# Tightened stage lags and reordered per-engine stage lists in the in-order edge pipeline, with matching routing splits and bank hand-over constants

A Trainium2 kernel in raw Bass, reviewed for correctness before it was run.

## The reference

~~~python
import numpy as np
import jax
import jax.numpy as jnp
def _softmax(x, axis=-1):
    return jax.nn.softmax(x, axis=axis)
def _gelu(x):
    return jax.nn.gelu(x, approximate=True)
def _silu(x):
    return jax.nn.silu(x)
def _sigmoid(x):
    return jax.nn.sigmoid(x)
def _layernorm(x, axis=-1, eps=1e-05):
    m = jnp.mean(x, axis=axis, keepdims=True)
    v = jnp.var(x, axis=axis, keepdims=True)
    return (x - m) / jnp.sqrt(v + eps)
def _scatter_add(tgt, idx, src, axis=0):
    return tgt.at[idx].add(src)
def _segment_sum(src, seg, n):
    return jax.ops.segment_sum(src, seg, n)
kernel_name = 'mk_gnn_ffn_d1_gnn_r32_c3d6ba'
def setup_inputs(seed: int=0):
    np.random.seed(seed)
    _w = jnp.asarray
    def _rec_inputs():
        import jax
        import jax.numpy as jnp
        _gk = jax.random.key(seed)
        x = -0.0006008 + 1.001 * jax.random.normal(jax.random.fold_in(_gk, 1), (3125, 256), jnp.float32)
        _s = jax.random.randint(jax.random.fold_in(_gk, 2), (25000,), 0, 3125, jnp.int32)
        _d = jax.random.randint(jax.random.fold_in(_gk, 3), (25000,), 0, 3125, jnp.int32)
        _loop = jnp.arange(3125, dtype=jnp.int32)
        src = jnp.concatenate([_s, _d, _loop])
        dst = jnp.concatenate([_d, _s, _loop])
        _o = jnp.argsort(dst, stable=True)
        src = src[_o]
        dst = dst[_o]
        edge_attr_64 = 5.96457e-05 + 0.999887 * jax.random.normal(jax.random.fold_in(_gk, 12), (53125, 64), jnp.float32)
        node_vec1 = jax.random.uniform(jax.random.fold_in(_gk, 13), (3125, 1), jnp.float32, 0.0, 0.999943)
        return (x, src, dst, edge_attr_64, node_vec1)
    x, src, dst, edge_attr_64, node_vec1 = _rec_inputs()
    def _L0_gnn_setup():
        import jax, jax.numpy as jnp
        import numpy as np
        N_NODES = 10000
        N_EDGES = 5000
        IN_FEATS = 256
        E_DIMS = 64
        NEG_SLOPE = 0.01
        key = jax.random.key(seed)
        ks = jax.random.split(key, 8)
        h = jax.random.normal(ks[0], (N_NODES, IN_FEATS), dtype=jnp.float32)
        w = jax.random.normal(ks[1], (N_EDGES, E_DIMS), dtype=jnp.float32)
        snorm_n = jax.random.uniform(ks[2], (N_NODES, 1), dtype=jnp.float32)
        edge_src = jax.random.randint(ks[3], (N_EDGES,), 0, N_NODES, dtype=jnp.int64)
        edge_dst = jax.random.randint(ks[4], (N_EDGES,), 0, N_NODES, dtype=jnp.int64)
        W_self = jax.random.normal(ks[5], (IN_FEATS, IN_FEATS), dtype=jnp.float32) * np.sqrt(2.0 / IN_FEATS)
        W_func = jax.random.normal(ks[6], (IN_FEATS, IN_FEATS), dtype=jnp.float32) * np.sqrt(2.0 / IN_FEATS)
        W_att = jax.random.normal(ks[7], (1, 2 * IN_FEATS + E_DIMS), dtype=jnp.float32) * np.sqrt(2.0 / (2 * IN_FEATS + E_DIMS))
        return {'h': h, 'w': w, 'snorm_n': snorm_n, 'edge_src': edge_src, 'edge_dst': edge_dst, 'W_self': W_self, 'W_func': W_func, 'W_att': W_att}
    _L0_gnn_all = _L0_gnn_setup()
    _L0_gnn_in = {k: v for k, v in _L0_gnn_all.items() if k in ('W_self', 'W_func', 'W_att')}
    del _L0_gnn_all
    def _L0_ffn_setup():
        import jax, jax.numpy as jnp
        import numpy as np
        N_EXPERTS = 8
        TOP_K = 2
        key = jax.random.key(seed)
        ks = jax.random.split(key, 5)
        B, T, C, E, H = (8, 64, 256, 8, 682)
        scale = 1.0 / np.sqrt(C)
        return {'x': jax.random.normal(ks[0], (B, T, C), dtype=jnp.float32), 'router_w': jax.random.normal(ks[1], (E, C), dtype=jnp.float32) * scale, 'w1': jax.random.normal(ks[2], (E, H, C), dtype=jnp.float32) * scale, 'w2': jax.random.normal(ks[3], (E, C, H), dtype=jnp.float32) * (1.0 / np.sqrt(H)), 'w3': jax.random.normal(ks[4], (E, H, C), dtype=jnp.float32) * scale}
    _L0_ffn_all = _L0_ffn_setup()
    _L0_ffn_in = {k: v for k, v in _L0_ffn_all.items() if k in ('router_w', 'w1', 'w2', 'w3')}
    del _L0_ffn_all
    return {'x': x, 'src': src, 'dst': dst, 'edge_attr_64': edge_attr_64, 'node_vec1': node_vec1, 'L0_gnn_W_self': _L0_gnn_in['W_self'], 'L0_gnn_W_func': _L0_gnn_in['W_func'], 'L0_gnn_W_att': _L0_gnn_in['W_att'], 'L0_ffn_router_w': _L0_ffn_in['router_w'], 'L0_ffn_w1': _L0_ffn_in['w1'], 'L0_ffn_w2': _L0_ffn_in['w2'], 'L0_ffn_w3': _L0_ffn_in['w3']}
def reference(x, src, dst, edge_attr_64, node_vec1, L0_gnn_W_self, L0_gnn_W_func, L0_gnn_W_att, L0_ffn_router_w, L0_ffn_w1, L0_ffn_w2, L0_ffn_w3):
    import jax
    import jax.numpy as jnp
    def _L0_gnn_ref(h, w, snorm_n, edge_src, edge_dst, W_self, W_func, W_att):
        import jax, jax.numpy as jnp
        import numpy as np
        N_NODES = 10000
        N_EDGES = 5000
        IN_FEATS = 256
        E_DIMS = 64
        NEG_SLOPE = 0.01
        N = h.shape[0]
        h_s = h @ W_self.T
        z = h @ W_func.T
        concat_z = jnp.concatenate([z[edge_src], z[edge_dst], w], axis=-1)
        e = jax.nn.leaky_relu(concat_z @ W_att.T, negative_slope=NEG_SLOPE)[:, 0]
        m = jax.ops.segment_max(e, edge_dst, num_segments=N)
        e_exp = jnp.exp(e - m[edge_dst])
        denom = jax.ops.segment_sum(e_exp, edge_dst, num_segments=N)
        alpha = e_exp / denom[edge_dst]
        agg = jax.ops.segment_sum(alpha[:, None] * z[edge_src], edge_dst, num_segments=N)
        h_new = h_s + agg
        deg = jax.ops.segment_sum(jnp.ones_like(e), edge_dst, num_segments=N)
        h_new = jnp.where(deg[:, None] > 0, h_new, h)
        h_new = jax.nn.relu(h_new)
        return h + h_new
    def _L0_ffn_ref(x, router_w, w1, w2, w3):
        import jax, jax.numpy as jnp
        import numpy as np
        N_EXPERTS = 8
        TOP_K = 2
        B, T, C = x.shape
        flat = x.reshape(-1, C)
        logits = flat @ router_w.T
        probs = jax.nn.softmax(logits, axis=-1)
        topk_probs, topk_idx = jax.lax.top_k(probs, TOP_K)
        topk_probs = topk_probs / (jnp.sum(topk_probs, axis=-1, keepdims=True) + 1e-09)
        onehot = jax.nn.one_hot(topk_idx, N_EXPERTS, dtype=flat.dtype)
        gates = jnp.einsum('nk,nke->ne', topk_probs, onehot)
        h1 = jnp.einsum('nc,ehc->neh', flat, w1)
        h3 = jnp.einsum('nc,ehc->neh', flat, w3)
        h = jax.nn.silu(h1) * h3
        y = jnp.einsum('neh,ech->nec', h, w2)
        out = jnp.einsum('ne,nec->nc', gates, y)
        return out.reshape(B, T, C)
    x = x + _L0_gnn_ref(_layernorm(x, axis=-1), edge_attr_64, node_vec1, src, dst, L0_gnn_W_self, L0_gnn_W_func, L0_gnn_W_att)
    x = x + _L0_ffn_ref(_layernorm(x, axis=-1)[None], L0_ffn_router_w, L0_ffn_w1, L0_ffn_w2, L0_ffn_w3)[0]
    return x
_drawn_inputs = setup_inputs
def setup_inputs(seed=0):
    import zlib
    import numpy as np
    out = dict(_drawn_inputs(seed))
    spreads = {}
    factors = {}
    for name, (base, spread) in spreads.items():
        noise = np.random.default_rng([zlib.crc32(name.encode()), seed]).standard_normal(out[name].shape)
        drawn = base * np.exp(spread * noise) if base else spread * noise
        out[name] = jnp.asarray(drawn.astype(out[name].dtype))
    for name, factor in factors.items():
        out[name] = (out[name] * factor).astype(out[name].dtype)
    return out
~~~

## The kernel before

This version passed the check below.

Parts that the change does not touch are left out, as marked.

~~~python
from contextlib import ExitStack
import concourse.bass as bass
from concourse import mybir
P = 128
N, C, EDGES, EF = 3125, 256, 53125, 64
E, H = 8, 682
TILES = -(-N // P)
NP = TILES * P
G = 512
KG = G // P
LOADS = 8
GROUPS = -(-EDGES // (LOADS * G)) * LOADS
RING = 4
PAIRS = GROUPS * TILES
PAD_DST = TILES * P
AHEAD = 12
BATCH = 4
BC = BATCH * KG
WIN = 40
PAIR = 2 * G
SETTLED = 12
BY_ACT = 2
BEHIND = SETTLED // BATCH + 2
W_RING = 5
W_GROUPS = 4
W_LOADS = GROUPS // W_GROUPS
PARTS = ((0, 16), (16, 40), (40, 72), (72, GROUPS))
PART_AT = (0, 0, 9, 20)
COPY_AT = (0, 7, 18, 29)
PART_LOADS = [(a // W_GROUPS, b // W_GROUPS) for a, b in PARTS]
VECTORS_AT = {**{n + 2: n for n in range(10, 23)}, 30: 23, 31: 24, 32: 25}
X_LOADS = ((0, 1), (1, 2), (3, 4), (7, 6), (13, 6), (19, 6))
BLOCKS = [(a, min(G, NP - a)) for a in range(0, NP, G)]
ZR = C + 2
TR = C + E
X_SLOTS = TILES * C // (KG * ZR)
KC = C // P
HC = [(a, min(P, H - a)) for a in range(0, H, P)]
NH = len(HC)
HA = 3 * P
HB = H - HA
REST = HC[-1][1]
HALF_P = P // 2
HPAD = NH * P
W1_AT, W3_AT, W2_AT = 0, KC * H, 2 * KC * H
WE = W2_AT + NH * C
RAW = 3
PIECES = ((0, 2 * WE // 3), (2 * WE // 3, WE))
CHUNKS = [(i * WE // 8, (i + 1) * WE // 8) for i in range(8)]
SLOTS = (2 * N + E * (P - 1)) // P
DUMP = NP
OUT_ROWS = NP + P
NODE_RING = AHEAD // BATCH
SUM_LAG = 4
SLOPE = 0.01
QE = GROUPS * G // P
EXPERTS_AFTER = (44,)
BUSY_FROM, BUSY_TO = GROUPS - SETTLED - 7, GROUPS - SETTLED + 2
LAST_AT = BATCH * (TILES - 2) + 1
PEEL = GROUPS // AHEAD
SP_PEEL = GROUPS // AHEAD
ROUTES = ((0, 8), (8, 16), (16, TILES))
RB = max(hi - lo for lo, hi in ROUTES)
ROUTE_RING = 2
RANK_AT = 2 * BC
CHUNK = 3
CHUNKS_OF = [-(-2 * (hi - lo) // CHUNK) for lo, hi in ROUTES]
CELLS = E * TILES
HALF_CELLS = CELLS // 2
HALF_ID = 1600
LATE = max(H + 2 * HPAD + 2 * C + C, KC * NP)
EPS = 1e-5
MASKED = -1e30
NO_MAX = -1e26
assert GROUPS <= P and PAIRS % LOADS == 0 and AHEAD % BATCH == 0 and GROUPS % BATCH == 0
assert HALF_CELLS <= P and NP <= 2 * HALF_ID and HALF_ID <= 2048
assert SLOTS % RING == 0 and GROUPS % 2 == 0 and SETTLED % BATCH == 0
def build(nc, x, src, src_batch, dst, dst_by_edge, dst_ends, mark_rows, wt, w_func, w_func_t, w_self_t, att_nodes, att_edge,
          router, experts, out):
    fp32, i32, fp16, fp32r = mybir.dt.float32, mybir.dt.int32, mybir.dt.float16, mybir.dt.float32r
    ALU, ACT, AX = mybir.AluOpType, mybir.ActivationFunctionType, mybir.AxisListType
    ztab = nc.dram_tensor("ztab", [NP, ZR], fp32, kind="Internal").ap()
    marks_tab = nc.dram_tensor("marks_tab", [2, QE + 2, P], fp32, kind="Internal").ap()
    ttab = nc.dram_tensor("ttab", [NP, TR], fp32, kind="Internal").ap()
    with ExitStack() as ctx:
        def sb(name, shape, dt=fp32):
            return ctx.enter_context(nc.sbuf_tensor(name, shape, dt))
        def sem(name):
            return ctx.enter_context(nc.semaphore(name))
        with nc.sbuf_tensor("early", [P, 5, WE], fp32) as early:
# ... lines 91 to 93 left out
        W = sb("W", [P, RAW, WE])
# ... lines 95 to 288 left out
        ps = [ctx.enter_context(nc.psum_tensor(f"bank{b}", [P, 512], fp32)) for b in range(8)]
# ... lines 290 to 385 left out
        with ExitStack() as way:
            def way_sem(name):
                return way.enter_context(nc.semaphore(name))
# ... lines 389 to 411 left out
        with ExitStack() as way:
            def way_sem(name):
                return way.enter_context(nc.semaphore(name))
# ... lines 415 to 434 left out
        block = ctx.enter_context(nc.Block())
        def run(eng, total, ring, peel, stages):
            def turn(r, k):
                for lag, stage in stages:
# ... lines 439 to 506 left out
        def branch(eng, in_order, general):
# ... lines 508 to 511 left out
            with eng.Else():
                in_order()
        def batch(k, r):
            return r * (AHEAD // BATCH) + k // BATCH
        def pair_no(k, r):
            return r * (AHEAD // 2) + k // 2
        def tiled(stage):
            def at_group(t, k, r):
                if t == LAST_AT:
# ... lines 521 to 535 left out
        def _(sp):
# ... lines 537 to 585 left out
            def gates_store():
                early = ROUTES[-1][0]
                gates_out = ttab[:, C:TR].rearrange("(t p) e -> p t e", p=P)
                sp.wait_ge(gates_ready, len(ROUTES) - 1)
                sp.dma_start(gates_out[:, 0:early, :], gates[:, 0:early, :]).then_inc(gates_stored, 16)
                sp.wait_ge(gates_ready, len(ROUTES))
                sp.dma_start(gates_out[:, early:TILES, :], gates[:, early:TILES, :]).then_inc(gates_stored, 16)
            def expert_load(e):
                sp.dma_start(W[:, e, :], experts[e, :, :]).then_inc(experts_in[e % RAW], 16)
            def node_load(j, k, r):
                if at_least(j, NODE_RING):
                    sp.wait_ge(xhn_ready, j - NODE_RING + 1)
# ... lines 598 to 602 left out
            def in_order():
                def src_load(t, k, r):
                    if k % BATCH:
                        return
                    if at_least(t, AHEAD):
                        for i in range(BATCH):
                            sp.wait_ge(z_gathered[k + i], 16 * KG * r)
                        src_of(k // BATCH, batch(k, r))
                    if isinstance(t, int) and t == AHEAD - BATCH:
                        later_vectors(2 * W_RING)
                    if isinstance(t, int) and t in EXPERTS_AFTER:
                        if t == EXPERTS_AFTER[0]:
                            sp.wait_ge(vec_used, W_LOADS)
                        expert_load(EXPERTS_AFTER.index(t))
                def vectors_later(t, k, r):
                    if isinstance(t, int) and t in VECTORS_AT:
                        vectors_load(VECTORS_AT[t])
                def marks_load(t, k, r):
                    if k % BATCH:
                        return
                    b = batch(k, r)
                    slot = k // BATCH
                    if at_least(t, AHEAD):
                        sp.wait_ge(runs_ready, b - AHEAD // BATCH + 1)
                    for i, (of, lo) in enumerate(((0, 0), (0, 1), (1, 2), (1, 1))):
                        sp.dma_start(run_marks[slot][0:BC, i * P:(i + 1) * P],
                                     marks_tab[of, bass.ds(b * BC + lo, BC), :]).then_inc(run_marks_in[slot], 16)
                run(sp, GROUPS, AHEAD, SP_PEEL, [(0, src_load), (0, vectors_later), (0, marks_load),
                                                 (SETTLED + 13, tiled(node_load))])
                sp.wait_ge(sums_added, GROUPS // 2)
                sp.wait_ge(next_added, GROUPS // 2)
                expert_load(1)
                gates_store()
                expert_load(2)
            def general():
                later_vectors(W_LOADS)
                sp.wait_ge(edge_score_ready, len(PARTS))
                def load(n, k, r):
                    g = group(n)
                    if at_least(n, LOADS):
                        sp.wait_ge(load_gathered[k], 16 * KG * r)
                    sp.dma_start(src_in[:, k, :], src[bass.ds(g, 1), :, :].rearrange("g p k -> p (g k)"))\
                        .then_inc(src_dst_loaded[k], 16)
                    if at_least(n, LOADS):
                        sp.wait_ge(masked, n - LOADS + 1)
                    sp.dma_start(dst_in[:, k * G:(k + 1) * G], dst[bass.ds(g, 1), :].to_broadcast([P, G]))\
                        .then_inc(src_dst_loaded[k], 16)
                def loaded(n, k, r):
                    sp.wait_ge(src_dst_loaded[k], 32 * (r + 1))
                    sp.sem_inc(dst_here_now, 1)
                run(sp, PAIRS, LOADS, 2, [(0, load), (2, loaded)])
                sp.wait_ge(stream_over, 1)
                run(sp, TILES, NODE_RING, TILES // NODE_RING, [(0, node_load)])
                for e in range(RAW):
                    expert_load(e)
# ... lines 658 to 762 left out
        def _(act):
# ... lines 764 to 802 left out
            nc.scalar.activation(acc[:, :], zero_rows[:, 0:1].to_broadcast([P, (TILES + 1) * ZR]), ACT.Copy)\
                .then_inc(ones_set, 1)
            def share_of(j, k, r):
                act.wait_ge(den_ready, j + 1)
                if at_least(j, 1):
                    act.wait_ge(aggT_psum, j)
                nc.scalar.activation(share, acc[:, cols(j, ZR, C)], ACT.Copy,
                                     scale=inv_den[:, cols(j, 1)]).then_inc(share_ready, 1)
            def aggT_copy(j, k, r):
                act.wait_ge(aggT_psum, j + 1)
                if at_least(j, 1):
                    act.wait_ge(hs_psum, j)
                nc.scalar.activation(aggT, ps[4][:, C:2 * C], ACT.Copy).then_inc(aggT_ready, 1)
            def idle_of(j, k, r):
                act.wait_ge(den_ready, j + 1)
                act.wait_ge(x_loaded[k], 48 * (r + 1))
                if at_least(j, NODE_RING):
                    act.wait_ge(x2_ready, j - NODE_RING + 1)
                nc.scalar.activation(idle[:, k, :], hn_in[:, k, :], ACT.Copy,
                                     scale=no_edge[:, cols(j, 1)]).then_inc(idle_ready, 1)
            def std2(j, k, r):
                act.wait_ge(stats2_ready, j + 1)
                nc.scalar.activation(norm2[:, k, 0:1], mv2[:, k, 1:2], ACT.Sqrt, bias=eps[:, 0:1])\
                    .then_inc(std2_ready, 1)
            def hn_second(j, k, r):
                act.wait_ge(norm2_ready, j + 1)
                if at_least(j, NODE_RING):
                    act.wait_ge(both_stored[k], 32 * r)
                    act.wait_ge(hn2T_psum, j - NODE_RING + 1)
                nc.scalar.activation(hn[:, k, :], x2[:, k, :], ACT.Identity, bias=norm2[:, k, 2:3],
                                     scale=norm2[:, k, 1:2]).then_inc(hn2_ready, 1)
            def hn2T_copy(j, k, r):
                act.wait_ge(hn2T_psum, j + 1)
                if at_least(j, 1):
                    act.wait_ge(logit_psum, j)
                nc.scalar.activation(hn2T, router_bank(j)[:, 0:C], ACT.Copy).then_inc(hn2T_ready, 1)
            def x2_store(j, k, r):
                act.wait_ge(x2_ready, j + 1)
                act.dma_start(out[cols(j, P), :], x2[:, k, :]).then_inc(both_stored[k], 16)
            def hn2_store(j, k, r):
                act.wait_ge(hn2_ready, j + 1)
                act.dma_start(ttab[cols(j, P), 0:C], hn[:, k, :]).then_inc(both_stored[k], 16)
# ... lines 845 to 857 left out
            def in_order():
                def later_scores(t, k, r):
                    for part in range(1, len(PARTS)):
                        if isinstance(t, int) and t == COPY_AT[part]:
                            scores_copy(part)
                def route(t, k, r):
                    b, i = early_route(t)
                    if i == 1:
                        exp_of(b)
                def back_copy(t, k, r):
                    if k % BATCH:
                        return
                    act.wait_ge(runs_back, batch(k, r) + 1)
                    if at_least(t, BATCH):
                        act.wait_ge(top_ready, batch(k, r))
                    nc.scalar.activation(back_sb, ps[4][:, 0:2 * BC], ACT.Copy).then_inc(back_ready, 1)
                def exps(t, k, r):
                    if k % BATCH:
                        return
                    act.wait_ge(below_ready, batch(k, r) + 1)
                    nc.scalar.activation(prob[:, k * KG:k * KG + BC], below, ACT.Exp).then_inc(prob_ready, 1)
                    act.wait_ge(prob_ready, batch(k, r) + 1)
                    nc.scalar.activation(prob_neg[:, k * KG:k * KG + BC], prob[:, k * KG:k * KG + BC], ACT.Copy,
                                         scale=-1.0).then_inc(neg_ready, 1)
                def distance(t, k, r):
                    for c in range(BY_ACT):
                        last = nc.scalar.activation(dist[:, k % 2, c * P:(c + 1) * P], iota_row[:, :], ACT.Abs,
                                                    bias=dst_at[:, cols(t * KG + c, 1)], scale=-1.0)
                    last.then_inc(dist_ready, 1)
                def spread(t, k, r):
                    act.wait_ge(neg_ready, batch(k, r) + 1)
                    act.wait_ge(dist_ready, t + 1)
                    if at_least(t, 3):
                        act.wait_ge(sums_psum, t - 2)
                    for c in range(BY_ACT):
                        at = k * KG + c
                        last = nc.scalar.activation(prob_hot[:, k % 3, c * P:(c + 1) * P], dist[:, k % 2, c * P:(c + 1) * P],
                                                    ACT.Relu, bias=prob[:, at:at + 1], scale=prob_neg[:, at:at + 1])
                    last.then_inc(hot_prob, 1)
                run(act, GROUPS, AHEAD, PEEL, [(7, exps), (7, spread), (6, back_copy), (6, distance), (0, later_scores),
                                               (SETTLED + 12, tiled(aggT_copy)), (SETTLED + 10, tiled(share_of)),
                                               (SETTLED + 10, tiled(idle_of)), (SETTLED + 16, tiled(std2)),
                                               (SETTLED + 15, tiled(x2_store)), (SETTLED + 18, tiled(hn_second)),
                                               (SETTLED + 20, tiled(hn2T_copy)), (SETTLED + 19, tiled(hn2_store)),
                                               (SETTLED + 22, route)])
                exp_of(len(ROUTES) - 1)
                act.wait_ge(experts_in[0], 16)
                act.wait_ge(sums_psum, GROUPS)
                split_hi(act, 0)
                second_hi()
                keep_tokens()
            def general():
                for part in range(1, len(PARTS)):
                    scores_copy(part)
                def q_copy(s, k, r):
                    if at_least(s, RING):
                        act.wait_ge(scores_psum, s - RING + 1)
                    act.wait_ge(q_of_load, s + 1)
                    nc.scalar.activation(q_step[:, k, :], q[:, cols(s % LOADS, KG)], ACT.Copy).then_inc(q_ready, 1)
                def exps(s, k, r):
                    b = k % 2
                    act.wait_ge(bias_ready, s + 1)
                    if at_least(s, 2):
# ... lines 921 to 979 left out
        def _(pe):
# ... lines 981 to 1052 left out
            def share_T(j, k, r):
# ... lines 1054 to 1058 left out
                last.then_inc(aggT_psum, 1)
            def node_parts(j, k, r):
                pe.wait_ge(x_loaded[k], 48 * (r + 1))
                if at_least(j, 1):
# ... lines 1063 to 1069 left out
                last.then_inc(hs_psum, 1)
            def hn2_T(j, k, r):
                pe.wait_ge(hn2_ready, j + 1)
                if 1 <= j < TILES - 1:
                    pe.wait_ge(logit_ready, j)
                transposed(router_bank(j), hn[:, k, :]).then_inc(hn2T_psum, 1)
            def logits_of(j, k, r):
                pe.wait_ge(hn2T_ready, j + 1)
                for c in range(KC):
# ... lines 1079 to 1094 left out
            def rank_of(b):
# ... lines 1096 to 1104 left out
                last = mm(ranks, ones[:, 0:P], prefix[:, :, 0:n], start=False, stop=True)
                if b == len(ROUTES) - 1:
                    totals = ps[5][:, RANK_AT + RB * E:RANK_AT + (RB + 1) * E]
                    mm(totals, ones[:, 0:P], seen, start=True, stop=False)
                    last = mm(totals, ones[:, 0:P], prefix[:, :, n - 1], start=False, stop=True)
                last.then_inc(rank_psum, 1)
            def tokens_of(b, i):
                pe.wait_ge(onehot_ready, chunk_no(b, i) + 1)
                for q, j, at in chunk(b, i):
                    last = mm(ps[1][0:HALF_CELLS, 0:2 * P], hot_cell[:, at, :], hot_row[:, at, :], start=(b == 0 and q == 0),
                              stop=(b == len(ROUTES) - 1 and q == 2 * (ROUTES[b][1] - ROUTES[b][0]) - 1))
                last.then_inc(token_psum, 1)
            def slots_of():
                pe.wait_ge(pick_ready, 2)
                for h in range(2):
                    last = mm(ps[2][:, 0:SLOTS], kept[0:HALF_CELLS, h, :], pick[0:HALF_CELLS, h, :], start=(h == 0),
                              stop=(h == 1))
                last.then_inc(token_psum, 1)
            def in_order():
                def route(t, k, r):
                    b, i = early_route(t)
                    if BUSY_FROM <= t < BUSY_TO:
                        stay_busy(2)
                    if i == 6:
                        pe.wait_ge(top_ready, min(ROUTES[b][1] + 8, GROUPS // BATCH))
                        rank_of(b)
                    elif b is not None and i >= 9:
                        tokens_of(b, i - 9)
                def later_scores(t, k, r):
                    for part in range(1, len(PARTS)):
                        if isinstance(t, int) and 0 <= t - PART_AT[part] < PART_LOADS[part][1] - PART_LOADS[part][0]:
                            scores_of(PART_LOADS[part][0] + t - PART_AT[part])
                        if isinstance(t, int) and t == COPY_AT[part] + 1:
                            scores_back(part)
                def score_rows_of(t, k, r):
                    if k % BATCH:
                        return
                    at = k * KG
                    pe.wait_ge(e_ready, t + BATCH + 1 if not isinstance(t, int) else min(t + BATCH + 1, GROUPS))
                    if at_least(t, BATCH):
                        pe.wait_ge(runs_ready, batch(k, r))
                    for i, (lo, order) in enumerate(((0, ident), (1, ident), (2, mirror), (1, mirror))):
                        last = mm(ps[0][0:BC, i * P:(i + 1) * P], e_ring[:, at + lo:at + lo + BC], order[:, :],
                                  start=True, stop=True)
                    last.then_inc(rows_psum, 1)
                def runs_T(t, k, r):
                    if k % BATCH:
                        return
                    pe.wait_ge(runs_ready, batch(k, r) + 1)
                    if at_least(t, BATCH):
                        pe.wait_ge(back_ready, batch(k, r))
                    if at_least(t, BEHIND * BATCH):
                        pe.wait_ge(aggT_ready, batch(k, r) - BEHIND + 1)
                    for i in range(2):
                        last = mm(ps[4][:, i * BC:(i + 1) * BC], run_max[0:BC, (2 * i + 1) * P:(2 * i + 2) * P],
                                  ident[0:BC, 0:BC], start=True, stop=True)
                    last.then_inc(runs_back, 1)
                def mirror_back(t, k, r):
                    if k % BATCH:
                        return
                    pe.wait_ge(back_ready, batch(k, r) + 1)
                    for b, (lo, hi) in enumerate(ROUTES[:-1]):
                        if batch(k, r) == hi + 8:
                            pe.wait_ge(choice_ready, 3 * b + 3)
                    mm(ps[5][:, 0:BC], mirror[:, :], back_sb[:, BC:2 * BC], start=True, stop=True).then_inc(mirrored, 1)
                def share_behind(j, k, r):
                    rows_back = j + BEHIND
                    pe.wait_ge(back_ready, min(rows_back, GROUPS // BATCH) if isinstance(j, int) else rows_back)
                    share_T(j, k, r)
                def weighted(t, k, r):
                    u = pair_no(k, r)
                    pe.wait_ge(hot_prob, t + 1)
                    pe.wait_ge(hot_prob_too, t + 1)
                    if k % 2 == 0 and at_least(u, 2):
                        pe.wait_ge(sums_added, u - 1)
                        pe.wait_ge(next_added, u - 1)
                    for c in range(KG):
                        last = mm(ps[2 + k // 2 % 2][:, 0:ZR], prob_hot[:, k % 3, c * P:(c + 1) * P], zg[:, k * KG + c, :],
                                  start=(k % 2 == 0 and c == 0), stop=(k % 2 == 1 and c == KG - 1))
                    last.then_inc(sums_psum, 1)
                run(pe, GROUPS, AHEAD, PEEL, [(4, score_rows_of), (8, weighted), (6, mirror_back),
                                              (SETTLED + 11, tiled(share_behind)), (SETTLED + 13, tiled(node_parts)),
                                              (SETTLED + 19, tiled(hn2_T)), (SETTLED + 21, tiled(logits_of)),
                                              (5, runs_T), (SETTLED + 22, route), (0, later_scores)])
                route_rest(len(ROUTES) - 1)
            def general():
                for part in range(1, len(PARTS)):
                    for n in range(*PART_LOADS[part]):
                        scores_of(n)
                    scores_back(part)
                pe.wait_ge(edge_score_ready, len(PARTS))
                def scores(s, k, r):
                    pe.wait_ge(q_ready, s + 1)
                    if at_least(s, 2):
                        pe.wait_ge(max_done, s - 1)
                    for c in range(KG):
                        last = mm(ps[k % 2][:, c * P:(c + 1) * P], q_step[:, k, c:c + 1].to_broadcast([P, P]),
                                  ident[:, :], start=True, stop=True)
                    last.then_inc(scores_psum, 1)
                def prob_T(s, k, r):
                    b = k % 2
                    pe.wait_ge(probn_ready, s + 1)
                    if at_least(s, 2):
                        pe.wait_ge(probT_ready, s - 1)
                    transposed(ps[2 + b], prob_n[:, b, :], KG).then_inc(probT_psum, 1)
                def weighted(s, k, r):
                    b = k % 2
                    at = once(pe, (s % LOADS) * (KG * ZR))
# ... lines 1213 to 1286 left out
        def _(dve):
# ... lines 1288 to 1392 left out
            def den_of(j, k, r):
# ... lines 1394 to 1398 left out
                v.reciprocal(inv_den[:, cols(j, 1)], den_col[:, cols(j, 1)]).then_inc(den_ready, 1)
            def x_plus_hn(j, k, r):
                dve.wait_ge(x_loaded[k], 48 * (r + 1))
                v.tensor_tensor(x_hn[:, k, :], x_in[:, k, :], hn_in[:, k, :], ALU.add).then_inc(xhn_ready, 1)
            def where_edge(j, k, r):
                dve.wait_ge(hs_psum, j + 1)
                dve.wait_ge(idle_ready, j + 1)
                v.scalar_tensor_tensor(idle[:, k, :], ps[6][:, 0:C], has_edge[:, cols(j, 1)], idle[:, k, :],
                                       ALU.mult, ALU.add).then_inc(or_idle, 1)
            def residual(j, k, r):
                dve.wait_ge(or_idle, j + 1)
                dve.wait_ge(xhn_ready, j + 1)
# ... lines 1411 to 1413 left out
                v.scalar_tensor_tensor(x2[:, k, :], idle[:, k, :], 0.0, x_hn[:, k, :], ALU.max, ALU.add)\
                    .then_inc(x2_ready, 1)
            def stats2(j, k, r):
                dve.wait_ge(x2_ready, j + 1)
                v.bn_stats(st6[:, k, :], x2[:, k, :]).then_inc(bn2_done, 1)
            def mean_var2(j, k, r):
                dve.wait_ge(bn2_done, j + 1)
                held(dve)
                v.bn_aggr(mv2[:, k, :], st6[:, k, :]).then_inc(stats2_ready, 1)
            def inv_std2(j, k, r):
                dve.wait_ge(std2_ready, j + 1)
                v.reciprocal(norm2[:, k, 1:2], norm2[:, k, 0:1]).then_inc(rstd2_ready, 1)
            def neg_mean2(j, k, r):
                dve.wait_ge(rstd2_ready, j + 1)
                v.scalar_tensor_tensor(norm2[:, k, 2:3], mv2[:, k, 0:1], -1.0, norm2[:, k, 1:2], ALU.mult,
                                       ALU.mult).then_inc(norm2_ready, 1)
            def logit_copy(j, k, r):
                dve.wait_ge(logit_psum, j + 1)
                v.tensor_copy(logits[:, cols(j, E)], router_bank(j)[:, C:C + E]).then_inc(logit_ready, 1)
# ... lines 1433 to 1449 left out
            def first_choice(b):
                lo, hi, n, lg, over_e, view = tiles_of(b)
                best = per_tile[:, 0, 0:n]
                dve.wait_ge(logit_ready, hi)
                link(v.tensor_reduce(best, lg, AX.X, ALU.max))
                v.tensor_tensor(view(shift_l), lg, over_e(best), ALU.subtract).then_inc(shifted, 1)
# ... lines 1456 to 1476 left out
            def gates_of(b):
# ... lines 1478 to 1486 left out
                link(v.reciprocal(inv, inv))
                v.tensor_tensor(gates[:, lo:hi, :], view(rest), over_e(inv), ALU.mult).then_inc(gates_ready, 1)
            def ranks_of(b):
                lo, hi, n, lg, over_e, view = tiles_of(b)
# ... lines 1491 to 1554 left out
            def in_order():
                count[0] = links_before
                def route(t, k, r):
                    b, i = early_route(t)
                    if i == 0:
# ... lines 1560 to 1571 left out
                at_window = []
                def later_scores(t, k, r):
                    for part in range(1, len(PARTS)):
                        if isinstance(t, int) and t == COPY_AT[part] + 3:
                            scores_kept(part)
                def runs(t, k, r):
                    if k % BATCH:
                        return
# ... lines 1580 to 1585 left out
                    v.tensor_tensor_scan(run_max[0:BC, :], run_marks[k // BATCH][0:BC, :], ps[0][0:BC, 0:G], MASKED,
                                         ALU.add, ALU.max).then_inc(runs_ready, 1)
                def plus_s1(t, k, r):
                    at_window.append(window(dve, t))
                    dve.wait_ge(z_gathered[k], 16 * KG * (r + 1))
                    v.tensor_tensor(score0[:, k % 2, :], edge_score[:, cols(t, KG)],
                                    zg[:, k * KG:(k + 1) * KG, C], ALU.add).then_inc(with_s1, 1)
                    v.tensor_tensor(hot, near, dst_rel[:, cols(t, KG)].unsqueeze(2).to_broadcast([P, KG, WIN]),
                                    ALU.is_equal).then_inc(hot_ready, 1)
                def s2_at(t, k, r):
                    dve.wait_ge(hot_ready, t + 1)
                    v.tensor_tensor(hot_s2, hot, s2_row[:, bass.ds(at_window.pop(), WIN)].unsqueeze(1)
                                    .to_broadcast([P, KG, WIN]), ALU.mult).then_inc(hot_s2_ready, 1)
                def s2_sum(t, k, r):
                    dve.wait_ge(hot_s2_ready, t + 1)
                    v.tensor_reduce(from_dst[:, k % 2, :], hot_s2, AX.X, ALU.add).then_inc(from_dst_ready, 1)
                def plus_s2(t, k, r):
                    dve.wait_ge(with_s1, t + 1)
                    dve.wait_ge(from_dst_ready, t + 1)
                    v.tensor_tensor(score1[:, k % 2, :], score0[:, k % 2, :], from_dst[:, k % 2, :], ALU.add)\
                        .then_inc(with_both, 1)
                def leaky(t, k, r):
                    dve.wait_ge(with_both, t + 1)
                    places = [(1 + k * KG, 0, KG)]
# ... lines 1610 to 1616 left out
                    last.then_inc(e_ready, 1)
                def largest(t, k, r):
                    if k % BATCH:
                        return
                    b = batch(k, r)
                    dve.wait_ge(back_ready, b + 1)
                    dve.wait_ge(mirrored, b + 1)
                    v.tensor_tensor(seg_max, back_sb[:, 0:BC], ps[5][:, 0:BC], ALU.max).then_inc(top_ready, 1)
                def spread_rest(t, k, r):
                    dve.wait_ge(prob_ready, batch(k, r) + 1)
                    if at_least(t, 3):
                        dve.wait_ge(sums_psum, t - 2)
# ... lines 1629 to 1632 left out
                    last.then_inc(hot_prob_too, 1)
                def shifted_down(t, k, r):
                    if k % BATCH:
                        return
                    dve.wait_ge(top_ready, batch(k, r) + 1)
                    v.tensor_tensor(below, e_ring[:, 1 + k * KG:1 + k * KG + BC], seg_max, ALU.subtract)\
                        .then_inc(below_ready, 1)
                def add_sums(t, k, r):
                    if k % 2 == 0:
                        return
                    u = pair_no(k, r)
                    at = tile_at(dve, t - 1)
                    dve.wait_ge(sums_psum, t + 1)
                    if isinstance(t, int) and t == 1:
                        dve.wait_ge(ones_set, 2)
                    if at_least(u, 1):
                        dve.wait_ge(sums_added, u)
                        dve.wait_ge(next_added, u)
                    for to, of, done in ((at, here_first, sums_added), (at + ZR, here_next, next_added)):
                        v.scalar_tensor_tensor(acc[:, bass.ds(to, ZR)], ps[2 + k // 2 % 2][:, 0:ZR], of[:, cols(t - 1, 1)],
                                               acc[:, bass.ds(to, ZR)], ALU.mult, ALU.add).then_inc(done, 1)
                def settled_den(j, k, r):
                    pairs = j * (BATCH // 2) + SETTLED // 2
                    if isinstance(j, int):
                        pairs = min(pairs, GROUPS // 2)
                    dve.wait_ge(sums_added, pairs)
                    dve.wait_ge(next_added, pairs)
                    den_of(j, k, r)
                run(dve, GROUPS, AHEAD, PEEL, [(5, runs), (7, largest), (0, plus_s1), (7, shifted_down), (9, add_sums),
                                               (0, s2_at), (SETTLED + 9, tiled(settled_den)),
                                               (SETTLED + 14, tiled(where_edge)), (0, s2_sum),
                                               (SETTLED + 13, tiled(x_plus_hn)), (SETTLED + 14, tiled(residual)),
                                               (0, plus_s2), (SETTLED + 15, tiled(stats2)), (SETTLED + 17, tiled(inv_std2)),
                                               (0, leaky), (SETTLED + 15, tiled(mean_var2)),
                                               (SETTLED + 17, tiled(neg_mean2)), (SETTLED + 22, tiled(logit_copy)),
                                               (7, spread_rest), (0, later_scores), (SETTLED + 22, route)])
                v.memset(tick[:, :], 0.0).then_inc(stream_over, 1)
                route_rest(len(ROUTES) - 1)
            def general():
                for part in range(1, len(PARTS)):
                    scores_kept(part)
                dve.wait_ge(ones_set, 2)
                v.memset(scal_by_tile[:, :, 2], NO_MAX).then_inc(scal_set, 1)
                v.tensor_scalar(scal_by_tile[:, :, 1], scal_by_tile[:, :, 0], SLOPE, None, ALU.mult).then_inc(scal_set, 1)
                dve.wait_ge(scal_set, 2)
                def mask_of(s, k, r):
                    dve.wait_ge(dst_here_now, s + 1)
                    v.tensor_scalar(mask[:, k % 2, :], dst_in[:, cols(s % LOADS, G)], node(s),
                                    MASKED, ALU.not_equal, ALU.mult).then_inc(masked, 1)
                def largest(s, k, r):
                    b = k % 2
                    dve.wait_ge(masked, s + 1)
                    dve.wait_ge(scores_psum, s + 1)
                    held(dve)
# ... lines 1687 to 1689 left out
                def with_s2(s, k, r):
                    dve.wait_ge(max_done, s + 1)
                    v.tensor_scalar(small[:, k, 1:2], small[:, k, 0:1], terms(s)[:, 0:1], None, ALU.add)\
                        .then_inc(plus_s2, 1)
                def leaky(s, k, r):
                    dve.wait_ge(plus_s2, s + 1)
                    v.scalar_tensor_tensor(small[:, k, 2:3], small[:, k, 1:2], SLOPE, small[:, k, 1:2], ALU.mult,
                                           ALU.max).then_inc(leaky_done, 1)
# ... lines 1698 to 1724 left out
                dve.wait_ge(acc_done, PAIRS)
                v.memset(tick[:, :], 0.0).then_inc(stream_over, 1)
                run(dve, TILES, NODE_RING, TILES // NODE_RING, [(0, den_of), (0, x_plus_hn), (2, where_edge), (2, residual), (2, stats2),
                                                   (2, mean_var2), (3, inv_std2), (3, neg_mean2), (6, logit_copy)])
# ... lines 1729 to 1796 left out
def kernel(x, src, dst, edge_attr_64, node_vec1, L0_gnn_W_self, L0_gnn_W_func, L0_gnn_W_att,
# ... lines 1798 to 1841 left out
    args = [nc.dram_tensor(k, a.shape, mybir.dt.from_np(a.dtype), kind="ExternalInput").ap()
            for k, a in arrays.items()]
    out = nc.dram_tensor("out_rows", (OUT_ROWS, C), mybir.dt.float32, kind="ExternalOutput").ap()
# ... lines 1845 to 1848 left out
~~~

## The change

The change shortens the software pipeline of the in-order path, so that each node tile reaches its gates and stores several group steps sooner and the drain after the last edge group is shorter. Stage lags on the sync, scalar, tensor and vector engines are cut, and stages within a step are reordered so that each engine meets its inputs about when they are ready. `BEHIND`, the router splits, the busy window and the `hi + 6` hand-over of bank 5 follow the new lags. The sync engine now holds back the later expert loads until `stream_over`.

~~~diff
--- before.py
+++ after.py
@@ -19,9 +19,9 @@
 WIN = 40
 PAIR = 2 * G
 SETTLED = 12
 BY_ACT = 2
-BEHIND = SETTLED // BATCH + 2
+BEHIND = SETTLED // BATCH + 1
 W_RING = 5
 W_GROUPS = 4
 W_LOADS = GROUPS // W_GROUPS
 PARTS = ((0, 16), (16, 40), (40, 72), (72, GROUPS))
@@ -54,13 +54,13 @@
 SUM_LAG = 4
 SLOPE = 0.01
 QE = GROUPS * G // P
 EXPERTS_AFTER = (44,)
-BUSY_FROM, BUSY_TO = GROUPS - SETTLED - 7, GROUPS - SETTLED + 2
+BUSY_FROM, BUSY_TO = GROUPS - SETTLED - 6, GROUPS - SETTLED + 2
 LAST_AT = BATCH * (TILES - 2) + 1
 PEEL = GROUPS // AHEAD
 SP_PEEL = GROUPS // AHEAD
-ROUTES = ((0, 8), (8, 16), (16, TILES))
+ROUTES = ((0, 8), (8, 17), (17, TILES))
 RB = max(hi - lo for lo, hi in ROUTES)
 ROUTE_RING = 2
 RANK_AT = 2 * BC
 CHUNK = 3
@@ -627,11 +627,10 @@
                     for i, (of, lo) in enumerate(((0, 0), (0, 1), (1, 2), (1, 1))):
                         sp.dma_start(run_marks[slot][0:BC, i * P:(i + 1) * P],
                                      marks_tab[of, bass.ds(b * BC + lo, BC), :]).then_inc(run_marks_in[slot], 16)
                 run(sp, GROUPS, AHEAD, SP_PEEL, [(0, src_load), (0, vectors_later), (0, marks_load),
-                                                 (SETTLED + 13, tiled(node_load))])
-                sp.wait_ge(sums_added, GROUPS // 2)
-                sp.wait_ge(next_added, GROUPS // 2)
+                                                 (SETTLED + 6, tiled(node_load))])
+                sp.wait_ge(stream_over, 1)
                 expert_load(1)
                 gates_store()
                 expert_load(2)
             def general():
@@ -893,14 +892,13 @@
                         at = k * KG + c
                         last = nc.scalar.activation(prob_hot[:, k % 3, c * P:(c + 1) * P], dist[:, k % 2, c * P:(c + 1) * P],
                                                     ACT.Relu, bias=prob[:, at:at + 1], scale=prob_neg[:, at:at + 1])
                     last.then_inc(hot_prob, 1)
-                run(act, GROUPS, AHEAD, PEEL, [(7, exps), (7, spread), (6, back_copy), (6, distance), (0, later_scores),
-                                               (SETTLED + 12, tiled(aggT_copy)), (SETTLED + 10, tiled(share_of)),
-                                               (SETTLED + 10, tiled(idle_of)), (SETTLED + 16, tiled(std2)),
-                                               (SETTLED + 15, tiled(x2_store)), (SETTLED + 18, tiled(hn_second)),
-                                               (SETTLED + 20, tiled(hn2T_copy)), (SETTLED + 19, tiled(hn2_store)),
-                                               (SETTLED + 22, route)])
+                run(act, GROUPS, AHEAD, PEEL, [(5, back_copy), (SETTLED + 11, tiled(std2)), (SETTLED + 7, tiled(share_of)),
+                                               (SETTLED + 7, tiled(idle_of)), (6, spread), (SETTLED + 8, tiled(aggT_copy)),
+                                               (SETTLED + 12, tiled(hn2T_copy)), (5, distance), (5, exps),
+                                               (SETTLED + 11, tiled(x2_store)), (SETTLED + 11, tiled(hn_second)),
+                                               (SETTLED + 12, tiled(hn2_store)), (0, later_scores), (SETTLED + 13, route)])
                 exp_of(len(ROUTES) - 1)
                 act.wait_ge(experts_in[0], 16)
                 act.wait_ge(sums_psum, GROUPS)
                 split_hi(act, 0)
@@ -1125,9 +1123,9 @@
                     b, i = early_route(t)
                     if BUSY_FROM <= t < BUSY_TO:
                         stay_busy(2)
                     if i == 6:
-                        pe.wait_ge(top_ready, min(ROUTES[b][1] + 8, GROUPS // BATCH))
+                        pe.wait_ge(top_ready, min(ROUTES[b][1] + 6, GROUPS // BATCH))
                         rank_of(b)
                     elif b is not None and i >= 9:
                         tokens_of(b, i - 9)
                 def later_scores(t, k, r):
@@ -1163,9 +1161,9 @@
                     if k % BATCH:
                         return
                     pe.wait_ge(back_ready, batch(k, r) + 1)
                     for b, (lo, hi) in enumerate(ROUTES[:-1]):
-                        if batch(k, r) == hi + 8:
+                        if batch(k, r) == hi + 6:
                             pe.wait_ge(choice_ready, 3 * b + 3)
                     mm(ps[5][:, 0:BC], mirror[:, :], back_sb[:, BC:2 * BC], start=True, stop=True).then_inc(mirrored, 1)
                 def share_behind(j, k, r):
                     rows_back = j + BEHIND
@@ -1181,12 +1179,12 @@
                     for c in range(KG):
                         last = mm(ps[2 + k // 2 % 2][:, 0:ZR], prob_hot[:, k % 3, c * P:(c + 1) * P], zg[:, k * KG + c, :],
                                   start=(k % 2 == 0 and c == 0), stop=(k % 2 == 1 and c == KG - 1))
                     last.then_inc(sums_psum, 1)
-                run(pe, GROUPS, AHEAD, PEEL, [(4, score_rows_of), (8, weighted), (6, mirror_back),
-                                              (SETTLED + 11, tiled(share_behind)), (SETTLED + 13, tiled(node_parts)),
-                                              (SETTLED + 19, tiled(hn2_T)), (SETTLED + 21, tiled(logits_of)),
-                                              (5, runs_T), (SETTLED + 22, route), (0, later_scores)])
+                run(pe, GROUPS, AHEAD, PEEL, [(4, score_rows_of), (5, mirror_back), (SETTLED + 12, tiled(hn2_T)),
+                                              (6, weighted), (SETTLED + 7, tiled(share_behind)),
+                                              (SETTLED + 9, tiled(node_parts)), (SETTLED + 12, tiled(logits_of)),
+                                              (4, runs_T), (SETTLED + 13, route), (0, later_scores)])
                 route_rest(len(ROUTES) - 1)
             def general():
                 for part in range(1, len(PARTS)):
                     for n in range(*PART_LOADS[part]):
@@ -1657,16 +1655,15 @@
                         pairs = min(pairs, GROUPS // 2)
                     dve.wait_ge(sums_added, pairs)
                     dve.wait_ge(next_added, pairs)
                     den_of(j, k, r)
-                run(dve, GROUPS, AHEAD, PEEL, [(5, runs), (7, largest), (0, plus_s1), (7, shifted_down), (9, add_sums),
-                                               (0, s2_at), (SETTLED + 9, tiled(settled_den)),
-                                               (SETTLED + 14, tiled(where_edge)), (0, s2_sum),
-                                               (SETTLED + 13, tiled(x_plus_hn)), (SETTLED + 14, tiled(residual)),
-                                               (0, plus_s2), (SETTLED + 15, tiled(stats2)), (SETTLED + 17, tiled(inv_std2)),
-                                               (0, leaky), (SETTLED + 15, tiled(mean_var2)),
-                                               (SETTLED + 17, tiled(neg_mean2)), (SETTLED + 22, tiled(logit_copy)),
-                                               (7, spread_rest), (0, later_scores), (SETTLED + 22, route)])
+                run(dve, GROUPS, AHEAD, PEEL, [(6, spread_rest), (SETTLED + 13, tiled(logit_copy)), (0, plus_s1), (4, runs),
+                                               (5, largest), (7, add_sums), (0, s2_at), (5, shifted_down),
+                                               (SETTLED + 6, tiled(settled_den)), (SETTLED + 10, tiled(where_edge)),
+                                               (SETTLED + 11, tiled(inv_std2)), (0, s2_sum), (SETTLED + 8, tiled(x_plus_hn)),
+                                               (SETTLED + 10, tiled(residual)), (SETTLED + 11, tiled(neg_mean2)),
+                                               (0, plus_s2), (SETTLED + 10, tiled(stats2)), (0, leaky),
+                                               (SETTLED + 10, tiled(mean_var2)), (0, later_scores), (SETTLED + 13, route)])
                 v.memset(tick[:, :], 0.0).then_inc(stream_over, 1)
                 route_rest(len(ROUTES) - 1)
             def general():
                 for part in range(1, len(PARTS)):
~~~

## The check

The check is the build for the chip, then a run in the instruction-level simulator with its race detector on. The run must end, and the outputs must be finite and agree with the reference within bounds. The ways it can end:

A. it passes
B. a data race: two accesses to the same memory (SBUF, PSUM or DRAM) that nothing orders, a PSUM bank conflict among them
C. a semaphore race: a wait that different increments can meet, or an increment or clear that is not ordered with a wait and can change what the wait sees
D. deadlock or hang: instructions wait on each other for ever, whether the build finds the cycle, the simulator stops, or the run times out
E. NaN or inf turns up in an output or on the way
F. wrong values: finite, but they differ from the reference by more than the check allows
G. a read of memory that was never written or still holds another tile's data, or an access out of bounds
H. the build refuses the kernel: no space, an operand or instruction that the hardware rules do not allow, or a check of the builder such as low-precision accumulation
I. the chip stops the program with an error

## The review, before the run

**Model.** `run` walks the stage list in the written order (`for lag, stage in stages`), so at step T a stage of lag L handles group T-L. There are 104 groups, 26 batches and 25 tiles. Tile j sits at group 4j, and the last tile at 93.

**Least trusted place: `(4, runs)` on the vector engine.**
- `score_rows_of(4b)` waits `e_ready` for `min(t + BATCH + 1, GROUPS)`, which is 4b+5. `leaky` raises `e_ready` once per group, so this means `leaky(4b+4)` has finished.
- The data needs this wait. The `lo = 2` slice reads `e_ring[:, at+2:at+18]`. Its last column, `at+17`, is the first column of the next group, because `leaky` writes from `1 + k * KG`.
- The clip to `GROUPS` shows there is no spare initial increment. With one, the last batch would not wait for group 103.
- `runs(4b)` scans `ps[0][0:BC, 0:G]`, which those matmuls fill. Its waits are among the lines left out, but it must wait for their `rows_psum` increment.
- Before, `runs` had lag 5, so it ran at step 4b+5, after `leaky(4b+4)` at step 4b+4.
- Now it runs at step 4b+4 as the fourth entry, after `(0, plus_s1)` and well before `(0, s2_at)`, `(0, s2_sum)`, `(0, plus_s2)` and `(0, leaky)`.

**With numbers, at T=4.** The vector engine has run `leaky(0..3)`, so `e_ready` is 4. It issues `plus_s1(4)` and then stops in `runs(0)`, waiting for `rows_psum` to reach 1. The tensor engine's first entry at T=4 is `score_rows_of(0)`, stopped at `e_ready >= 5`. The fifth increment is `leaky(4)`, queued behind `runs(0)` on the same in-order vector queue. Neither engine can move. The scalar engine then stops in `back_copy(0)`, waiting for `runs_back`. No other visible instruction raises either semaphore.

Moving `runs` after `leaky`, or restoring lag 5 with the chain behind it, would break the cycle. The `runs_T`, `back_copy`, `mirror_back` and `largest` lags (4, 5, 5, 5) all assume that `runs` can finish at lag 4.

**Checked and consistent otherwise.**
- Bank 4: `share_behind(j)` at 4j+19 waits for `back_copy(j+3)` at 4j+17. `runs_T(j+4)` at 4j+20 waits for `aggT_ready >= j+1`, raised at 4j+20. `BEHIND = 4` is right.
- `settled_den(j)` at 4j+18 needs pairs up to 2j+5. `add_sums(4j+11)` runs at 4j+18 and is listed earlier.
- `dist`: `spread(t-1)` precedes `distance(t)` in the same step, so two slots suffice.
- `prob_hot`: three slots, guarded by `sums_psum >= t - 2` on both writers.
- `below`: `exps(b-1)` at 4b+1 precedes `back_copy(b)` at 4b+5, which gates `largest` and `shifted_down`.
- Banks 2 and 3: `weighted(2u)` at 2u+6 waits for the add of pair u-2, which runs at 2u+4.
- Second norm: `std2`, `inv_std2`, `neg_mean2` and `hn_second` share lag 23, alternating between engines without a cycle. `hn2_T`, `hn2T_copy` and `logits_of` at 24 precede `logit_copy` at 25.
- Bank 5: largest batch hi+5 runs at 4hi+25 and mirror batch hi+6 at 4hi+29, which fits the shorter route lag. The exact start in `early_route` is not shown.
- `ROUTES`: the largest span is still 9 and `CHUNKS_OF` is still 6, 6, 6, so `RB` and the buffers keep their sizes.
- `stream_over` on the sync engine comes after all its in-loop loads, so the vector loop does not depend on anything behind it.
- Arithmetic and dtypes are unchanged.

**Chances:** A 7%, B 2%, C 1%, D 87%, E 0.5%, F 1%, G 0.5%, H 1%, I 0%.

Forecast: D

## The result

The version deadlocked.

~~~text
DeadlockException: Deadlock detected!
simulate(): machine quiescent with 46 timeline(s) still parked — deadlock:
  core 0 I-10536: parked on DeviceAcquire { device: Engine { engine: PE, component: WAIT_STAGE }, role: OTHER, parts: DeviceParts { mask: 65535, mode: 0 } }
  core 0 I-10536: parked on SemWait { wait: SyncWait { sync_type: semaphore, id: 235, ant_name: Some("e_ready"), wait_mode: sem_ge_imm, wait_value: Some(5), wait_reg: None }, receive_overhead_ns: 29 }
  core 0 I-10537: parked on DeviceAcquire { device: Engine { engine: PE, component: WAIT_STAGE }, role: OTHER, parts: DeviceParts { mask: 65535, mode: 0 } }
  core 0 I-10538: parked on DeviceAcquire { device: Engine { engine: PE, component: WAIT_STAGE }, role: OTHER, parts: DeviceParts { mask: 65535, mode: 0 } }
  core 0 I-10539: parked on DeviceAcquire { device: Engine { engine: PE, component: WAIT_STAGE }, role: OTHER, parts: DeviceParts { mask: 65535, mode: 0 } }
  core 0 I-10541: parked on DeviceAcquire { device: Engine { engine: PE, component: WAIT_STAGE }, role: OTHER, parts: DeviceParts { mask: 65535, mode: 0 } }
  core 0 I-10542: parked on DeviceAcquire { device: Engine { engine: PE, component: WAIT_STAGE }, role: OTHER, parts: DeviceParts { mask: 65535, mode: 0 } }
  core 0 I-10544: parked on DeviceAcquire { device: Engine { engine: PE, component: WAIT_STAGE }, role: OTHER, parts: DeviceParts { mask: 65535, mode: 0 } }
  core 0 I-10545: parked on DeviceAcquire { device: Engine { engine: PE, component: WAIT_STAGE }, role: OTHER, parts: DeviceParts { mask: 65535, mode: 0 } }
  core 0 I-10547: parked on DeviceAcquire { device: Engine { engine: PE, component: ISSUE_QUEUE }, role: OTHER, parts: DeviceParts { mask: 65535, mode: 0 } }
  core 0 I-15979: parked on SemWait { wait: SyncWait { sync_type: semaphore, id: 236, ant_name: Some("rows_psum"), wait_mode: sem_ge_imm, wait_value: Some(1), wait_reg: None }, receive_overhead_ns: 11 }
  core 0 I-1789: parked on SemWait { wait: SyncWait { sync_type: semaphore, id: 248, ant_name: Some("sums_psum"), wait_mode: sem_ge_imm, wait_value: Some(1), wait_reg: None }, receive_overhead_ns: 8 }
  core 0 I-23227: parked on DeviceAcquire { device: Engine { engine: Activation, component: WAIT_STAGE }, role: OTHER, parts: DeviceParts { mask: 65535, mode: 0 } }
  core 0 I-558: parked on SemWait { wait: SyncWait { sync_type: semaphore, id: 237, ant_name: Some("runs_ready"), wait_mode: sem_ge_imm, wait_value: Some(1), wait_reg: None }, receive_overhead_ns: 0 }
[cut]
~~~

## The repair

A later version passed the same check. Against the failing version:

~~~diff
--- before.py
+++ after.py
@@ -1174,22 +1174,22 @@
                     pe.wait_ge(hot_prob, t + 1)
                     pe.wait_ge(hot_prob_too, t + 1)
                     if k % 2 == 0 and at_least(u, 2):
                         pe.wait_ge(sums_added, u - 1)
                         pe.wait_ge(next_added, u - 1)
                     for c in range(KG):
                         last = mm(ps[2 + k // 2 % 2][:, 0:ZR], prob_hot[:, k % 3, c * P:(c + 1) * P], zg[:, k * KG + c, :],
                                   start=(k % 2 == 0 and c == 0), stop=(k % 2 == 1 and c == KG - 1))
                     last.then_inc(sums_psum, 1)
-                run(pe, GROUPS, AHEAD, PEEL, [(4, score_rows_of), (5, mirror_back), (SETTLED + 12, tiled(hn2_T)),
+                run(pe, GROUPS, AHEAD, PEEL, [(5, mirror_back), (SETTLED + 12, tiled(hn2_T)),
                                               (6, weighted), (SETTLED + 7, tiled(share_behind)),
                                               (SETTLED + 9, tiled(node_parts)), (SETTLED + 12, tiled(logits_of)),
-                                              (4, runs_T), (SETTLED + 13, route), (0, later_scores)])
+                                              (4, score_rows_of), (4, runs_T), (SETTLED + 13, route), (0, later_scores)])
                 route_rest(len(ROUTES) - 1)
             def general():
                 for part in range(1, len(PARTS)):
                     for n in range(*PART_LOADS[part]):
                         scores_of(n)
                     scores_back(part)
                 pe.wait_ge(edge_score_ready, len(PARTS))
                 def scores(s, k, r):
                     pe.wait_ge(q_ready, s + 1)
@@ -1564,19 +1564,19 @@
                         gates_of(b)
                     elif i == 7:
                         ranks_of(b)
                     elif b is not None and 8 <= i < 8 + CHUNKS_OF[b]:
                         one_hots(b, i - 8)
                 near = iota_row[:, 0:WIN].unsqueeze(1).to_broadcast([P, KG, WIN])
                 at_window = []
                 def later_scores(t, k, r):
                     for part in range(1, len(PARTS)):
-                        if isinstance(t, int) and t == COPY_AT[part] + 3:
+                        if isinstance(t, int) and t == COPY_AT[part] + 2:
                             scores_kept(part)
                 def runs(t, k, r):
                     if k % BATCH:
                         return
                     b = batch(k, r)
                     dve.wait_ge(rows_psum, b + 1)
                     dve.wait_ge(run_marks_in[k // BATCH], 16 * 4 * (r + 1))
                     if at_least(t, BATCH):
                         dve.wait_ge(runs_back, b)
@@ -1650,25 +1650,26 @@
                         v.scalar_tensor_tensor(acc[:, bass.ds(to, ZR)], ps[2 + k // 2 % 2][:, 0:ZR], of[:, cols(t - 1, 1)],
                                                acc[:, bass.ds(to, ZR)], ALU.mult, ALU.add).then_inc(done, 1)
                 def settled_den(j, k, r):
                     pairs = j * (BATCH // 2) + SETTLED // 2
                     if isinstance(j, int):
                         pairs = min(pairs, GROUPS // 2)
                     dve.wait_ge(sums_added, pairs)
                     dve.wait_ge(next_added, pairs)
                     den_of(j, k, r)
-                run(dve, GROUPS, AHEAD, PEEL, [(6, spread_rest), (SETTLED + 13, tiled(logit_copy)), (0, plus_s1), (4, runs),
+                run(dve, GROUPS, AHEAD, PEEL, [(6, spread_rest), (SETTLED + 13, tiled(logit_copy)), (0, plus_s1),
                                                (5, largest), (7, add_sums), (0, s2_at), (5, shifted_down),
                                                (SETTLED + 6, tiled(settled_den)), (SETTLED + 10, tiled(where_edge)),
                                                (SETTLED + 11, tiled(inv_std2)), (0, s2_sum), (SETTLED + 8, tiled(x_plus_hn)),
                                                (SETTLED + 10, tiled(residual)), (SETTLED + 11, tiled(neg_mean2)),
                                                (0, plus_s2), (SETTLED + 10, tiled(stats2)), (0, leaky),
-                                               (SETTLED + 10, tiled(mean_var2)), (0, later_scores), (SETTLED + 13, route)])
+                                               (SETTLED + 10, tiled(mean_var2)), (4, runs), (0, later_scores),
+                                               (SETTLED + 13, route)])
                 v.memset(tick[:, :], 0.0).then_inc(stream_over, 1)
                 route_rest(len(ROUTES) - 1)
             def general():
                 for part in range(1, len(PARTS)):
                     scores_kept(part)
                 dve.wait_ge(ones_set, 2)
                 v.memset(scal_by_tile[:, :, 2], NO_MAX).then_inc(scal_set, 1)
                 v.tensor_scalar(scal_by_tile[:, :, 1], scal_by_tile[:, :, 0], SLOPE, None, ALU.mult).then_inc(scal_set, 1)
                 dve.wait_ge(scal_set, 2)
~~~

## Which parts matter

Each of these was run through the same check:

- the repair without its part at lines 1183 to 1186 (from `run(pe, GROUPS, AHEAD, PEEL, [(4, score_rows_of), (5, mirror_back), (S`) of the failing version: passed the check
- only the part of the repair at lines 1183 to 1186 (from `run(pe, GROUPS, AHEAD, PEEL, [(4, score_rows_of), (5, mirror_back), (S`) of the failing version: deadlocked, as before
- only the part of the repair at lines 1573 to 1573 (from `if isinstance(t, int) and t == COPY_AT[part] + 3:`) of the failing version: deadlocked, as before
- only the part of the repair at lines 1659 to 1659 (from `run(dve, GROUPS, AHEAD, PEEL, [(6, spread_rest), (SETTLED + 13, tiled(`) of the failing version: deadlocked, as before
- only the part of the repair at lines 1665 to 1665 (from `(SETTLED + 10, tiled(mean_var2)), (0, later_scores), (SETTLED + 13, ro`) of the failing version: deadlocked, as before
- the repair without its part at lines 1573 to 1573 (from `if isinstance(t, int) and t == COPY_AT[part] + 3:`) of the failing version: deadlocked, as before

## Why

**The reported deadlock.** `run` calls the stages of a step in list order, so a stage of lag L handles group T-L at step T. The change gave `runs` on the vector engine lag 4 and put it fourth, in `(0, plus_s1), (4, runs)`. `(0, leaky)` stands far behind it in the same list.

Code order at T=4:

- Vector: `plus_s1(4)`, then `runs(0)`, and only later `leaky(4)`.
- Tensor: `score_rows_of(0)` is the first entry, and it is what fills `ps[0]` for `runs(0)`.

`runs(0)` holds the vector queue at `dve.wait_ge(rows_psum, b + 1)`, which is 1. `score_rows_of(0)` holds the tensor queue at `min(t + BATCH + 1, GROUPS)`, which is 5. `leaky` raises `e_ready` once per group, so after `leaky(0..3)` it stands at 4. The fifth increment belongs to `leaky(4)`, behind `runs(0)`. The increment that `runs(0)` needs belongs to the waiting `score_rows_of(0)`.

The tool shows both ends: I-10536 on PE at `e_ready` with `wait_value: Some(5)`, and I-15979 at `rows_psum` with `wait_value: Some(1)`. The wait on `runs_ready` for 1 is a consequence; its value fits `marks_load(12)`, where b - 3 + 1 = 1. The log does not identify the waiter on `sums_psum`.

In the passing version `runs` had lag 5, so `leaky(4)` at step 4 came before `runs(0)` at step 5.

**What cures it.** The edits at 1659 and 1665 are one move: `(4, runs)` leaves its early place and returns after `(0, leaky)` and `mean_var2`. At T=4 `leaky(4)` now brings `e_ready` to 5 before `runs(0)` waits. This removes the cycle; no wait was dropped. Each half alone deadlocked. The first alone drops `runs` from the list, so nothing there raises `runs_ready`. The second alone leaves the early `runs` in place.

**The second needed edit.** The repair without `COPY_AT[part] + 2` still deadlocked, so a second order was broken too. The waits in `scores_of`, `scores_back` and `scores_kept` are not printed, so this reading is an inference:

- With `+ 3`, `scores_kept(2)` runs at vector step 18 + 3 = 21, at the end of the list.
- `largest(16)` stands ahead of it, since 21 - 5 = 16. It waits for `mirrored`, raised by `mirror_back(16)` at tensor step 21.
- Tensor step 20 ends with `later_scores`, which starts part 3 there (`PART_AT[3]` is 20).

If those scores wait for `scores_kept(2)`, tensor step 20 waits for vector step 21, which waits for tensor step 21. Before the change `largest` had lag 7, and 21 - 7 = 14 starts no batch. With `+ 2` the call falls in step 20, ahead of `largest(16)`. The first part has no such clash, because 10 - 5 = 5 starts no batch.

**Not needed.** Moving `(4, score_rows_of)` on the tensor engine (1183 to 1186) plays no part: the repair without it passed. The smallest passing set shown is the move of `runs` together with `+ 2`.

**Not settled.** The log of the run without `+ 2` is not shown, so its parked waits are unknown. The `+ 2` and tensor edits together, without the move of `runs`, were not run; by the count above they leave the first cycle standing.

## On a chip

Yes: the chip would hang too. The Trainium skill's TensorE page gives the vector engine a strict FIFO queue and keeps matmuls in program order, so `leaky(4)` cannot pass the waiting `runs(0)`. Its page on debugging hangs lists an unsatisfiable set of semaphore waits as a cause of kernel hangs; no run on a chip is shown.

## The review in hindsight

The forecast was right, and so was the cause. The deciding step was placing `(4, runs)` against `(0, leaky)` inside one vector step and setting `e_ready >= 5` beside the four increments made so far. Both waits of that cycle, `e_ready` for 5 and `rows_psum` for 1, are in the tool's list.

The gap is in what the review did not look at; its remedy holds for the cycle it named. "Moving `runs` after `leaky`, or restoring lag 5 with the chain behind it, would break the cycle." The move does break that cycle, but the run of the repair without `COPY_AT[part] + 2` still deadlocked, so `runs` was not the only stage out of order.

The section "Checked and consistent otherwise" never takes up `later_scores`, whose trigger steps stayed fixed while the lags around them shrank. The waits inside `scores_of` and `scores_kept` are in lines left out, so the second cycle could not be proved. The printed constants still gave grounds for suspicion: `PART_AT[3]` is 20, `COPY_AT[2] + 3` is 21, and `largest` now has a batch start at step 21.

## What to carry to other kernels

When lags in a software pipeline shrink, write out neighbouring steps of each engine in list order and check that each stage stands behind the stages whose increments its producer needs. A stage moved into the same step as a producer can depend on the order within that step, on either engine.
Look also at stages triggered by fixed step numbers, because they do not move with the lags. After one cycle is found, keep searching: here the move that removed the reported one, even together with the tensor edit, was not enough.
